# A change to a kernel

A Trainium2 kernel in Tile for eight cores. Each change is traced through the code before it is run; then its result is given, and at the end why.

## The inputs

From the reference program:

~~~python
kernel_name = 'mk_early_fusion_d1_tok_img1024_r4_2694e1'
~~~

The reference program's inputs, by name, type and shape, before any split over the cores:

~~~text
x: bfloat16 [8, 128, 128, 3]
txt: bfloat16 [8, 128, 256]
L0_tok_W: bfloat16 [768, 256]
L0_attn_Wq: bfloat16 [256, 256]
L0_attn_gq: bfloat16 [256]
L0_attn_bq: bfloat16 [256]
L0_attn_Wk: bfloat16 [256, 256]
L0_attn_gk: bfloat16 [256]
L0_attn_bk: bfloat16 [256]
L0_attn_Wv: bfloat16 [256, 256]
L0_attn_gv: bfloat16 [256]
L0_attn_bv: bfloat16 [256]
L0_attn_Wp: bfloat16 [256, 256]
L0_attn_bp: bfloat16 [256]
L0_ffn_W_fc: bfloat16 [1024, 256]
L0_ffn_ln_w: bfloat16 [1024]
L0_ffn_ln_b: bfloat16 [1024]
L0_ffn_W_proj: bfloat16 [256, 1024]
~~~

## The kernel

This version passes the check below.

~~~python
import contextlib
from concourse import mybir, masks
BF = mybir.dt.bfloat16
F32 = mybir.dt.float32
ALU = mybir.AluOpType
ACT = mybir.ActivationFunctionType
AX = mybir.AxisListType
ET = mybir.EngineType
B = ("core_a", "core_b", "hbm")
NH = 1024
P = 96
def input_shard_spec():
    return {
        "x": (B, None, None, None),
        "txt": (B, None, None),
        "L0_ffn_W_fc": (B, None),
        "L0_ffn_W_proj": (None, B),
        "L0_ffn_ln_w": (B,),
        "L0_ffn_ln_b": (B,),
    }
def kernel(tc, ins, outs):
    nc = tc.nc
    out = outs[0]
    V, S, G, T, SP = nc.vector, nc.scalar, nc.gpsimd, nc.tensor, nc.sync
    with contextlib.ExitStack() as es:
        sb = es.enter_context(tc.sbuf_pool(name="sb", bufs=1))
        tp = es.enter_context(tc.psum_pool(name="tp", bufs=2))
        mm = es.enter_context(tc.psum_pool(name="mm", bufs=2))
        big = es.enter_context(tc.psum_pool(name="big", bufs=3))
        st = es.enter_context(tc.psum_pool(name="st", bufs=1))
        es.enter_context(tc.manual_schedule(engines={ET.PE, ET.Activation, ET.DVE, ET.Pool, ET.SP}))
        x_sb = sb.tile([128, 512], BF, name="x_sb")
        wt = sb.tile([112, 8, 256], BF, name="wt")
        hA = sb.tile([P, 256], BF, name="hA")
        hB = sb.tile([P, 256], BF, name="hB")
        wn = sb.tile([128, 4, 2, 256], BF, name="wn")
        wfc = sb.tile([128, 256], BF, name="wfc")
        wpj = sb.tile([128, 2, 128], BF, name="wpj")
        vl = sb.tile([32, 128], BF, name="vl")
        vb = sb.tile([32, 128], BF, name="vb")
        bp = sb.tile([P, 256], BF, name="bp")
        junk = sb.tile([128, 256], BF, name="junk")
        eps = sb.tile([128, 1], F32, name="eps")
        V.memset(junk[:], 0.0)
        V.memset(eps[:], 1e-5)
        scr = sb.tile([128, 1], F32, name="scr")
        S.activation(scr[:], eps[:], ACT.Sqrt)
        V.memset(x_sb[:, 0:64], 0.0)
        V.memset(x_sb[:, 448:512], 0.0)
        V.memset(wt[0:16], 0.0)
        V.memset(vl[:], 0.0)
        V.memset(vb[:], 0.0)
        SP.dma_start(out=x_sb[:, 64:448], in_=ins["x"][0].rearrange("p w c -> p (w c)"))
        SP.dma_start(out=wt[16:112], in_=ins["L0_tok_W"].rearrange("(g p) h -> p g h", g=8))
        SP.dma_start(out=hB[:], in_=ins["txt"][0, 32:128])
        SP.dma_start(out=hA[64:96], in_=ins["txt"][0, 0:32])
        SP.dma_start(out=wfc[:], in_=ins["L0_ffn_W_fc"][:, :])
        SP.dma_start(out=wpj[:], in_=ins["L0_ffn_W_proj"].rearrange("(k p) h -> p k h", p=128))
        for i, n in enumerate("qkv"):
            SP.dma_start(out=wn[:, i], in_=ins["L0_attn_W" + n].rearrange("(k p) d -> p k d", p=128))
        for i, n in enumerate(("ffn_ln_w", "ffn_ln_b")):
            SP.dma_start(out=vl[i:i + 1], in_=ins["L0_" + n].rearrange("(k p) -> k p", p=128))
        for i, n in enumerate(("gq", "gk", "gv", "bq", "bk", "bv")):
            SP.dma_start(out=vb[2 * i:2 * i + 2], in_=ins["L0_attn_" + n].rearrange("(k p) -> k p", p=128))
        SP.dma_start(out=wn[:, 3], in_=ins["L0_attn_Wp"].rearrange("(k p) d -> p k d", p=128))
        SP.dma_start(out=bp[:], in_=ins["L0_attn_bp"].rearrange("(o d) -> o d", o=1).broadcast_to([P, 256]))
        ident = sb.tile([128, 128], BF, name="ident")
        masks.make_identity(nc, ident[:])
        stt = st.tile([128, 512], F32, name="st")
        def warm(n):
            for _ in range(n):
                T.matmul(stt[:, 256:512], junk[:, 0:128], junk[:], start=True, stop=True)
        perm = sb.tile([128, 2, 8, 8], BF, name="perm")
        V.tensor_copy(perm[:], ident[:].rearrange("p (i g t) -> p t g i", g=8, t=2))
        xT = sb.tile([128, 9 * 64], BF, name="xT")
        V.memset(xT[:, 512:576], 0.0)
        ones_f = sb.tile([128, 128], F32, name="ones_f")
        V.memset(ones_f[:], 1.0)
        ones_b = sb.tile([128, 1], BF, name="ones_b")
        V.memset(ones_b[:], 1.0)
        flo = sb.tile([128, 1], F32, name="flo")
        V.memset(flo[:], 0.5e-6 / 8)
        mhalf = sb.tile([128, 6], F32, name="mhalf")
        V.memset(mhalf[:], -0.5)
        gs = sb.tile([128, 8, 2], F32, name="gs")
        bs = sb.tile([128, 8, 12], F32, name="bs")
        wg = sb.tile([128, 8, 516], BF, name="wg")
        fg = [sb.tile([P, 8, 256], BF, name="fg%d" % c) for c in range(2)]
        cc_es = contextlib.ExitStack()
        cc = cc_es.enter_context(tc.collective(
            replica_groups=[list(range(8))],
            shared_outs=[gs[:], bs[:], wg[:], fg[0][:], fg[1][:]], sems=5))
        bmask = sb.tile([128, 2, 128], BF, name="bmask")
        G.memset(bmask[:], 0.25)
        bm3 = bmask[:].rearrange("p a (j e) -> p a j e", e=16)
        G.affine_select(out=bm3, in_=bm3, pattern=[[0, 2], [-16, 8], [0, 16]], compare_op=ALU.is_ge, fill=0.0,
                        base=0, channel_multiplier=1)
        G.affine_select(out=bm3, in_=bm3, pattern=[[0, 2], [16, 8], [0, 16]], compare_op=ALU.is_ge, fill=0.0,
                        base=15, channel_multiplier=-1)
        xnT = sb.tile([128, 2, 2 * P], BF, name="xnT")
        s6 = sb.tile([P, 4, 6], F32, name="s6")
        mv = sb.tile([P, 4, 2], F32, name="mv")
        rs = sb.tile([P, 4], F32, name="rs")
        sd = sb.tile([P, 4], F32, name="sd")
        xn = sb.tile([P, 4, 256], BF, name="xn")
        def ln_scale(i):
            V.bn_aggr(mv[:, i], s6[:, i])
            S.activation(sd[:, i:i + 1], mv[:, i, 1:2], ACT.Sqrt, bias=eps[:P])
            V.reciprocal(rs[:, i:i + 1], sd[:, i:i + 1])
        def ln_apply(src, i):
            V.tensor_scalar(xn[:, i], src, mv[:, i, 0:1], rs[:, i:i + 1], op0=ALU.subtract, op1=ALU.mult)
        def ln_T(p, i):
            for k in range(2):
                T.transpose(p[:, k], xn[:, i, k * 128:(k + 1) * 128], ident[:P, :P])
        warm(9)
        for t in range(2):
            p = tp.tile([128, 8, 64], F32, name="tp")
            pv = p[:].rearrange("c g (i j) -> c g i j", j=8)
            for j in range(8):
                c0 = 64 + 48 * j - (16, 64)[t]
                T.matmul(pv[:, :, :, j], x_sb[:, c0:c0 + 128], perm[:, t], start=True, stop=True)
            sl = slice(64 * t, 64 * t + 64)
            for h in range(2):
                (V.tensor_copy if t == 0 else S.copy)(
                    xT[sl, 256 * h:256 * h + 256], p[sl, 4 * h:4 * h + 4].rearrange("c g k -> c (g k)"))
        warm(3)
        hp = mm.tile([P, 256], F32, name="mm")
        for g in range(8):
            T.matmul(hp[:], xT[0:112, g * 64:g * 64 + P], wt[:, g], start=(g == 0), stop=(g == 7))
        V.bn_stats(s6[:, 1], hB[:])
        ln_scale(1)
        ln_apply(hB[:], 1)
        V.bn_stats(s6[64:96, 0], hA[64:96])
        pB = mm.tile([128, 2, P], BF, name="mm")
        ln_T(pB, 1)
        gl = sb.tile([128, 2], F32, name="gl")
        ab = sb.tile([128, 256], BF, name="ab")
        S.activation(ab[:], wfc[:], ACT.Abs, accum_out=gl[:, 0:1])
        S.activation(ab[:], wpj[:].rearrange("p k h -> p (k h)"), ACT.Abs, accum_out=gl[:, 1:2])
        cc.remote_dma_broadcast_einops(gs[:], gl[:], remote_sem=cc.sems[0], repeat="R p f -> S p R f")
        cc.wait_inc(cc.sems[0], 16, acquire=[gs[:]])
        wT = sb.tile([128, 4, 2, 256], BF, name="wT")
        def w_T(w, pool, name, copy):
            p = pool.tile([128, 2, 256], BF, name=name)
            for k in range(2):
                for eb in range(2):
                    T.transpose(p[:, k, eb * 128:(eb + 1) * 128],
                                wn[:, w, eb, k * 128:(k + 1) * 128], ident[:])
            return lambda: copy(wT[:, w], p[:])
        ev_q = w_T(0, tp, "tp", S.copy)
        ev_k = w_T(1, tp, "tp", S.copy)
        ev_v = w_T(2, big, "big", V.tensor_copy)
        qkv = [big.tile([128, 2, 2 * P], F32, name="big") for _ in range(3)]
        bst = sb.tile([128, 4, 2, 6], F32, name="bst")
        bl = sb.tile([128, 12], F32, name="bl")
        def qkv_mm(w, eb, c):
            for k in range(2):
                T.matmul(qkv[w][:, eb, c * P:(c + 1) * P], wT[:, w, k, eb * 128:(eb + 1) * 128],
                         xnT[:, k, c * P:(c + 1) * P], start=(k == 0), stop=(k == 1))
        def qkv_st(j, c):
            V.bn_stats(bst[:, j, c], qkv[j // 2][:, j % 2, c * P:(c + 1) * P])
        ev_q()
        V.bn_stats(s6[0:64, 0], hp[0:64])
        V.bn_aggr(mv[:, 0], s6[:, 0])
        S.activation(sd[:, 0:1], mv[:, 0, 1:2], ACT.Sqrt, bias=eps[:P])
        S.copy(hA[0:64], hp[0:64])
        ev_k()
        V.tensor_copy(xnT[:, :, P:2 * P], pB[:])
        V.reciprocal(rs[:, 0:1], sd[:, 0:1])
        qkv_mm(0, 0, 1)
        qkv_mm(0, 1, 1)
        qkv_st(0, 1)
        ln_apply(hA[:], 0)
        ev_v()
        pA = mm.tile([128, 2, P], BF, name="mm")
        ln_T(pA, 0)
        V.tensor_copy(xnT[:, :, 0:P], pA[:])
        T.matmul(stt[:, 0:16], ones_f[:], gs[:].rearrange("p r f -> p (r f)"), start=True, stop=True)
        qkv_mm(1, 0, 1)
        qkv_mm(1, 1, 1)
        qkv_mm(2, 0, 1)
        qkv_mm(2, 1, 1)
        for j in (1, 2, 3):
            qkv_st(j, 1)
        th = sb.tile([128, 2, 8], F32, name="th")
        tpos = sb.tile([128, 2], F32, name="tpos")
        tneg = sb.tile([128, 2], F32, name="tneg")
        for i in range(2):
            S.activation(th[:, i], stt[:, 0:16].rearrange("p (r f) -> p f r", f=2)[:, i], ACT.Identity,
                         scale=0.5 / (256 * NH), bias=flo[:], accum_out=tpos[:, i:i + 1])
        S.mul(tneg[:], tpos[:], -1.0)
        for w, eb in ((2, 0), (0, 0), (1, 0), (2, 1), (0, 1), (1, 1)):
            qkv_mm(w, eb, 0)
        sq = sb.tile([128, 4, 2 * P], BF, name="sq")
        for eb in range(2):
            S.activation(sq[:, 2 * eb], qkv[2][:, eb], ACT.Identity, scale=1.0 / 48, accum_out=bl[:, 4 + eb:5 + eb])
            S.activation(sq[:, 2 * eb + 1], qkv[2][:, eb], ACT.Square, scale=48.0 ** -0.5,
                         accum_out=bl[:, 10 + eb:11 + eb])
        S.activation(scr[:], eps[:], ACT.Sigmoid)
        for j in (0, 2, 1, 3):
            qkv_st(j, 0)
        bview = bst[:].rearrange("p j c (h t) -> p t (j c h)", t=3)
        e2 = sb.tile([128, 16], F32, name="e2")
        V.tensor_mul(e2[:], bview[:, 1], bview[:, 1])
        V.tensor_reduce(bl[:, 0:4], bview[:, 1].rearrange("p (j q) -> p j q", q=4), axis=AX.X, op=ALU.add)
        V.scalar_tensor_tensor(e2[:], bview[:, 2], 1.0 / 48, e2[:], op0=ALU.mult, op1=ALU.add)
        V.tensor_reduce(bl[:, 6:10], e2[:].rearrange("p (j q) -> p j q", q=4), axis=AX.X, op=ALU.add)
        cc.remote_dma_broadcast_einops(bs[:], bl[:], remote_sem=cc.sems[1], repeat="R p f -> S p R f")
        cc.wait_inc(cc.sems[1], 16, acquire=[bs[:]])
        vp = tp.tile([128, 2, 32], BF, name="tp")
        T.transpose(vp[:, 0], vl[:], ident[:32, :32])
        T.transpose(vp[:, 1], vb[:], ident[:32, :32])
        w_T(3, tp, "tp", S.copy)()
        py = [mm.tile([P, 256], F32, name="mm") for _ in range(2)]
        for c, h in enumerate((hA, hB)):
            T.matmul(py[c][:], ident[:P, :P], h[:], start=True, stop=False)
            T.matmul(py[c][:], ident[:P, :P], bp[:], start=False, stop=False)
        lnv = sb.tile([128, 2], F32, name="lnv")
        V.tensor_scalar(lnv[:, 0:1], vp[:, 0, 0:1], NH ** 0.5, None, op0=ALU.mult)
        lnvb = sb.tile([128, 2], BF, name="lnvb")
        V.tensor_copy(lnvb[:, 0:1], lnv[:, 0:1])
        V.tensor_copy(lnvb[:, 1:2], vp[:, 0, 1:2])
        qn = sb.tile([128, 2, 256], BF, name="qn")
        qb = sb.tile([128, 2, 256], BF, name="qb")
        ws = (wfc[:], wpj[:].rearrange("p k h -> p (k h)"))
        def q_lo(i):
            V.tensor_scalar(qb[:, i], ws[i], tneg[:, i:i + 1], None, op0=ALU.is_lt)
        def q_hi(i):
            V.scalar_tensor_tensor(qn[:, i], ws[i], tpos[:, i:i + 1], qb[:, i], op0=ALU.is_gt, op1=ALU.subtract)
        q_lo(0)
        q_lo(1)
        q_hi(0)
        q_hi(1)
        warm(3)
        gm = sb.tile([128, 2, 6], F32, name="gm")
        V.tensor_scalar(gm[:, 0], vp[:, 1, 0:6], 4.0 * 32 ** 0.5, None, op0=ALU.mult)
        b4 = sb.tile([128, 6], F32, name="b4")
        V.tensor_scalar(b4[:], vp[:, 1, 6:12], 4.0, -4.0, op0=ALU.mult, op1=ALU.add)
        qp = [tp.tile([128, 2, 128], BF, name="tp") for _ in range(2)]
        def q_T(i):
            for k in range(2):
                T.transpose(qp[i][:, k], qn[:, i, k * 128:(k + 1) * 128], ident[:])
        qT = sb.tile([128, 516], BF, name="qT")
        qpT = sb.tile([128, 256], BF, name="qpT")
        q_T(0)
        S.copy(qT[:, 0:256], qp[0][:].rearrange("p a b -> p (a b)"))
        q_T(1)
        qps = qp[1][:].rearrange("p a b -> p (a b)")
        S.copy(qpT[:], qps)
        S.activation(qT[:, 256:512], qps, ACT.Copy, scale=lnv[:, 0:1])
        for k in range(2):
            T.matmul(stt[:, 16 + 2 * k:18 + 2 * k], qpT[:, k * 128:(k + 1) * 128], lnvb[:], start=True, stop=True)
        S.copy(qT[:, 512:516], stt[:, 16:20])
        bsum = sb.tile([128, 2, 6], F32, name="bsum")
        for i in range(2):
            V.tensor_reduce(bsum[:, i], bs[:, :, 6 * i:6 * i + 6].rearrange("p r b -> p b r"), axis=AX.X, op=ALU.add)
        bv = sb.tile([128, 6], F32, name="bv")
        V.scalar_tensor_tensor(bv[:], bsum[:, 0], 1.0 / 32, bsum[:, 0], op0=ALU.mult, op1=ALU.mult)
        V.tensor_sub(bv[:], bsum[:, 1], bv[:])
        V.tensor_scalar(bv[:], bv[:], 0.0, 32e-5, op0=ALU.max, op1=ALU.add)
        br = sb.tile([128, 6], F32, name="br")
        for js in (slice(4, 6), slice(0, 4)):
            G.tensor_tensor(br[:, js], bv[:, js], mhalf[:, js], op=ALU.pow)
        V.scalar_tensor_tensor(gm[:, 1], bsum[:, 0], 1.0 / 32, gm[:, 0], op0=ALU.mult, op1=ALU.mult)
        sc = sb.tile([128, 2, 6], F32, name="sc")
        bi = sb.tile([128, 6], F32, name="bi")
        def coef(js, n):
            V.tensor_mul(sc[:, :, js], gm[:, :, js], br[:, js].unsqueeze(1).broadcast_to([128, 2, n]))
            V.tensor_sub(bi[:, js], b4[:, js], sc[:, 1, js])
        coef(slice(4, 6), 2)
        cc.remote_dma_broadcast_einops(wg[:], qT[:], remote_sem=cc.sems[2], repeat="R p f -> S p R f")
        cc.wait_inc(cc.sems[2], 16, acquire=[wg[:]])
        coef(slice(0, 4), 4)
        vT = sb.tile([128, 2, 2 * P], BF, name="vT")
        qs = sb.tile([128, 2, 2 * P], BF, name="qs")
        ks = sb.tile([128, 2, 2 * P], BF, name="ks")
        vs = sb.tile([P, 2, 2, 128], BF, name="vs")
        vv = sb.tile([128, 2, 128], BF, name="vv")
        M = sb.tile([128, 2, 256], BF, name="M")
        qk = sb.tile([128, 2, 2 * P], BF, name="qk")
        def sig(d, w, eb):
            j = 2 * w + eb
            S.activation(d[:, eb], qkv[w][:, eb], ACT.Sigmoid, bias=bi[:, j:j + 1], scale=sc[:, 0, j:j + 1])
        warm(5)
        pt = [tp.tile([P, 2, 128], BF, name="tp") for _ in range(2)]
        pm = []
        for eb in range(2):
            sig(vT, 2, eb)
            for c in range(2):
                T.transpose(pt[eb][:, c], vT[:, eb, c * P:(c + 1) * P], ident[:])
            V.tensor_copy(vs[:, eb], pt[eb][:])
        for eb in range(2):
            sig(qs, 0, eb)
            sig(ks, 1, eb)
        for eb in range(2):
            for c in range(2):
                T.matmul(stt[:, 128 * eb:128 * eb + 128], vs[:, eb, c], vs[:, eb, c], start=(c == 0), stop=(c == 1))
            V.tensor_mul(vv[:, eb], stt[:, 128 * eb:128 * eb + 128], bmask[:, eb])
        for eb in range(2):
            pm.append(tp.tile([128, 256], F32, name="tp"))
            T.matmul(pm[eb][:], vv[:, eb], wT[:, 3, eb], start=True, stop=True)
            if eb == 0:
                V.tensor_copy(M[:, 0], pm[0][:])
                V.tensor_mul(qk[:, 0], qs[:, 0], ks[:, 0])
                V.tensor_mul(qk[:, 1], qs[:, 1], ks[:, 1])
            else:
                S.copy(M[:, 1], pm[1][:])
        for eb in range(2):
            for c in range(2):
                T.matmul(py[c][:], qk[:, eb, c * P:(c + 1) * P], M[:, eb], start=False, stop=(eb == 1))
        S.activation(scr[:], eps[:], ACT.Sqrt)
        warm(2)
        x2T = sb.tile([128, 2, 2 * P], BF, name="x2T")
        ubf = sb.tile([128, 4], F32, name="ubf")
        ubc = sb.tile([128, 2, 4], BF, name="ubc")
        V.bn_stats(s6[:, 2], py[0][:])
        V.bn_aggr(mv[:, 2], s6[:, 2])
        S.activation(sd[:, 2:3], mv[:, 2, 1:2], ACT.Sqrt, bias=eps[:P])
        V.bn_stats(s6[:, 3], py[1][:])
        V.reciprocal(rs[:, 2:3], sd[:, 2:3])
        V.bn_aggr(mv[:, 3], s6[:, 3])
        S.activation(sd[:, 3:4], mv[:, 3, 1:2], ACT.Sqrt, bias=eps[:P])
        ln_apply(py[0][:], 2)
        V.reciprocal(rs[:, 3:4], sd[:, 3:4])
        S.activation(scr[:], eps[:], ACT.Gelu)
        V.tensor_reduce(ubf[:], wg[:, :, 512:516].rearrange("p r f -> p f r"), axis=AX.X, op=ALU.add)
        G.tensor_copy(ubc[:, 0], ubf[:])
        G.tensor_sub(ubc[:, 1], ubf[:], ubc[:, 0])
        ln_apply(py[1][:], 3)
        warm(4)
        p2 = [tp.tile([128, 2, P], BF, name="tp") for _ in range(2)]
        for c in range(2):
            ln_T(p2[c], 2 + c)
            V.tensor_copy(x2T[:, :, c * P:(c + 1) * P], p2[c][:])
        hb = sb.tile([P, 2, 256], F32, name="hb")
        g = sb.tile([128, 8, 2 * P], BF, name="g")
        g2 = sb.tile([128, 8, 2 * P], BF, name="g2")
        pg = []
        pu = tp.tile([P, 4, 128], F32, name="tp")
        def rows():
            for q, s_ in enumerate((0, 2, 1, 3)):
                for i in range(2):
                    T.matmul(pu[:, q], ubc[:, i, s_:s_ + 1].broadcast_to([128, P]), ident[:],
                             start=(i == 0), stop=(i == 1))
        def ffn1(c):
            cs = slice(c * P, (c + 1) * P)
            for j4 in range(2):
                pf = big.tile([128, 4, P], F32, name="big")
                for i in range(4):
                    for k in range(2):
                        T.matmul(pf[:, i], wg[:, 4 * j4 + i, k * 128:(k + 1) * 128], x2T[:, k, cs],
                                 start=(k == 0), stop=(k == 1))
                js = slice(4 * j4, 4 * j4 + 4)
                S.activation(g[:, js, cs], pf[:], ACT.Gelu)
        def squares(c):
            cs = slice(c * P, (c + 1) * P)
            for j4 in range(2):
                js = slice(4 * j4, 4 * j4 + 4)
                V.tensor_mul(g2[:, js, cs], g[:, js, cs], g[:, js, cs])
        ss = []
        def ffn_stats(c):
            cs = slice(c * P, (c + 1) * P)
            ss.append((tp, big)[c].tile([P, 2], F32, name=("tp", "big")[c]))
            for f, src in enumerate((g, g2)):
                for j in range(8):
                    T.matmul(ss[c][:, f:f + 1], src[:, j, cs], ones_b[:], start=(j == 0), stop=(j == 7))
        def ffn2(c):
            cs = slice(c * P, (c + 1) * P)
            pg.append(mm.tile([P, 256], F32, name="mm"))
            for j in range(8):
                T.matmul(pg[c][:], g[:, j, cs], wg[:, j, 256:512], start=(j == 0), stop=(j == 7))
        mg = sb.tile([P, 2], F32, name="mg")
        vg = sb.tile([P, 2], F32, name="vg")
        rg = sb.tile([P, 2], F32, name="rg")
        f1 = sb.tile([P, 2, 256], F32, name="f1")
        f2 = sb.tile([P, 2, 256], BF, name="f2")
        def ffn_var(c):
            c1 = slice(c, c + 1)
            V.tensor_scalar(mg[:, c1], ss[c][:, 0:1], -1.0 / NH, None, op0=ALU.mult)
            V.tensor_scalar(vg[:, c1], ss[c][:, 0:1], mg[:, c1], ss[c][:, 1:2], op0=ALU.mult, op1=ALU.add)
            V.tensor_scalar(vg[:, c1], vg[:, c1], 0.0, NH * 1e-5, op0=ALU.max, op1=ALU.add)
            G.tensor_tensor(rg[:, c1], vg[:, c1], mhalf[:P, c1], op=ALU.pow)
        def ffn_f1(c):
            V.scalar_tensor_tensor(f1[:, c], ub[:, 0:256], mg[:, c:c + 1], pg[c][:],
                                   op0=ALU.mult, op1=ALU.add)
        def ffn_out(c):
            V.scalar_tensor_tensor(f2[:, c], f1[:, c], rg[:, c:c + 1], hb[:, c], op0=ALU.mult, op1=ALU.add)
            cc.remote_dma_broadcast_einops(fg[c][:], f2[:, c], remote_sem=cc.sems[3 + c], repeat="R p f -> S p R f")
            cc.wait_inc(cc.sems[3 + c], 16, acquire=[fg[c][:]])
        rows()
        ub = sb.tile([P, 512], F32, name="ub")
        S.copy(ub[:], pu[:].rearrange("p a b -> p (a b)"))
        ffn1(0)
        ffn1(1)
        for c in range(2):
            V.tensor_add(hb[:, c], py[c][:], ub[:, 256:512])
        squares(0)
        squares(1)
        ffn_stats(0)
        ffn2(0)
        ffn_var(0)
        ffn_stats(1)
        ffn2(1)
        ffn_f1(0)
        ffn_out(0)
        ffn_var(1)
        ffn_f1(1)
        ffn_out(1)
        cc_es.close()
        for c in range(2):
            SP.dma_start(out=out[:, c * P:(c + 1) * P, :].rearrange("r p f -> p r f"), in_=fg[c][:])
~~~

## The check

Each version is built for the chip and then run in the instruction-level simulator with its race detector on. The run must end, and the outputs must be finite and agree with the reference within bounds. A version can fail by a data race, a semaphore race, a deadlock, NaN or inf, wrong values, a read of memory that it has not written, or a refusal by the build. The simulator fills memory that was never written with NaN and refuses most reads of bytes that still belong to an earlier tile. Tile gives a tile its slot at its first write; tiles of one tag take their slots in the order in which the code first writes them, while other ready work may be reordered; a deadlock over slots is found when the kernel is built.

## Change 1, to the kernel above

~~~diff
--- before.py
+++ after.py
@@ -84,7 +84,7 @@
         V.memset(mhalf[:], -0.5)
         gs = sb.tile([128, 8, 2], F32, name="gs")
         bs = sb.tile([128, 8, 12], F32, name="bs")
-        wg = sb.tile([128, 8, 516], BF, name="wg")
+        wg = sb.tile([128, 8, 518], BF, name="wg")
         fg = [sb.tile([P, 8, 256], BF, name="fg%d" % c) for c in range(2)]
         cc_es = contextlib.ExitStack()
         cc = cc_es.enter_context(tc.collective(
@@ -159,28 +159,26 @@
                          xnT[:, k, c * P:(c + 1) * P], start=(k == 0), stop=(k == 1))
         def qkv_st(j, c):
             V.bn_stats(bst[:, j, c], qkv[j // 2][:, j % 2, c * P:(c + 1) * P])
-        ev_q()
         V.bn_stats(s6[0:64, 0], hp[0:64])
         V.bn_aggr(mv[:, 0], s6[:, 0])
         S.activation(sd[:, 0:1], mv[:, 0, 1:2], ACT.Sqrt, bias=eps[:P])
         S.copy(hA[0:64], hp[0:64])
+        ev_q()
         ev_k()
         V.tensor_copy(xnT[:, :, P:2 * P], pB[:])
         V.reciprocal(rs[:, 0:1], sd[:, 0:1])
         qkv_mm(0, 0, 1)
         qkv_mm(0, 1, 1)
-        qkv_st(0, 1)
         ln_apply(hA[:], 0)
         ev_v()
         pA = mm.tile([128, 2, P], BF, name="mm")
         ln_T(pA, 0)
         V.tensor_copy(xnT[:, :, 0:P], pA[:])
         T.matmul(stt[:, 0:16], ones_f[:], gs[:].rearrange("p r f -> p (r f)"), start=True, stop=True)
-        qkv_mm(1, 0, 1)
-        qkv_mm(1, 1, 1)
-        qkv_mm(2, 0, 1)
-        qkv_mm(2, 1, 1)
-        for j in (1, 2, 3):
+        for w, eb, c in ((2, 0, 1), (2, 1, 1), (2, 0, 0), (2, 1, 0), (1, 0, 1), (1, 1, 1),
+                         (0, 0, 0), (0, 1, 0), (1, 0, 0), (1, 1, 0)):
+            qkv_mm(w, eb, c)
+        for j in range(4):
             qkv_st(j, 1)
         th = sb.tile([128, 2, 8], F32, name="th")
         tpos = sb.tile([128, 2], F32, name="tpos")
@@ -189,15 +187,12 @@
             S.activation(th[:, i], stt[:, 0:16].rearrange("p (r f) -> p f r", f=2)[:, i], ACT.Identity,
                          scale=0.5 / (256 * NH), bias=flo[:], accum_out=tpos[:, i:i + 1])
         S.mul(tneg[:], tpos[:], -1.0)
-        for w, eb in ((2, 0), (0, 0), (1, 0), (2, 1), (0, 1), (1, 1)):
-            qkv_mm(w, eb, 0)
         sq = sb.tile([128, 4, 2 * P], BF, name="sq")
         for eb in range(2):
             S.activation(sq[:, 2 * eb], qkv[2][:, eb], ACT.Identity, scale=1.0 / 48, accum_out=bl[:, 4 + eb:5 + eb])
             S.activation(sq[:, 2 * eb + 1], qkv[2][:, eb], ACT.Square, scale=48.0 ** -0.5,
                          accum_out=bl[:, 10 + eb:11 + eb])
-        S.activation(scr[:], eps[:], ACT.Sigmoid)
-        for j in (0, 2, 1, 3):
+        for j in range(4):
             qkv_st(j, 0)
         bview = bst[:].rearrange("p j c (h t) -> p t (j c h)", t=3)
         e2 = sb.tile([128, 16], F32, name="e2")
@@ -210,16 +205,21 @@
         vp = tp.tile([128, 2, 32], BF, name="tp")
         T.transpose(vp[:, 0], vl[:], ident[:32, :32])
         T.transpose(vp[:, 1], vb[:], ident[:32, :32])
-        w_T(3, tp, "tp", S.copy)()
+        ev_p = w_T(3, tp, "tp", V.tensor_copy)
         py = [mm.tile([P, 256], F32, name="mm") for _ in range(2)]
         for c, h in enumerate((hA, hB)):
             T.matmul(py[c][:], ident[:P, :P], h[:], start=True, stop=False)
             T.matmul(py[c][:], ident[:P, :P], bp[:], start=False, stop=False)
-        lnv = sb.tile([128, 2], F32, name="lnv")
-        V.tensor_scalar(lnv[:, 0:1], vp[:, 0, 0:1], NH ** 0.5, None, op0=ALU.mult)
+        lnv = sb.tile([128, 1], F32, name="lnv")
         lnvb = sb.tile([128, 2], BF, name="lnvb")
-        V.tensor_copy(lnvb[:, 0:1], lnv[:, 0:1])
-        V.tensor_copy(lnvb[:, 1:2], vp[:, 0, 1:2])
+        gm = sb.tile([128, 2, 6], F32, name="gm")
+        b4 = sb.tile([128, 6], F32, name="b4")
+        S.mul(lnv[:], vp[:, 0, 0:1], NH ** 0.5)
+        S.mul(lnvb[:, 0:1], vp[:, 0, 0:1], NH ** 0.5)
+        S.copy(lnvb[:, 1:2], vp[:, 0, 1:2])
+        S.mul(gm[:, 0], vp[:, 1, 0:6], 4.0 * 32 ** 0.5)
+        S.activation(b4[:], vp[:, 1, 6:12], ACT.Copy, scale=4.0, bias=-4.0)
+        S.activation(scr[:], eps[:], ACT.Sigmoid)
         qn = sb.tile([128, 2, 256], BF, name="qn")
         qb = sb.tile([128, 2, 256], BF, name="qb")
         ws = (wfc[:], wpj[:].rearrange("p k h -> p (k h)"))
@@ -230,27 +230,11 @@
         q_lo(0)
         q_lo(1)
         q_hi(0)
-        q_hi(1)
-        warm(3)
-        gm = sb.tile([128, 2, 6], F32, name="gm")
-        V.tensor_scalar(gm[:, 0], vp[:, 1, 0:6], 4.0 * 32 ** 0.5, None, op0=ALU.mult)
-        b4 = sb.tile([128, 6], F32, name="b4")
-        V.tensor_scalar(b4[:], vp[:, 1, 6:12], 4.0, -4.0, op0=ALU.mult, op1=ALU.add)
+        warm(8)
         qp = [tp.tile([128, 2, 128], BF, name="tp") for _ in range(2)]
         def q_T(i):
             for k in range(2):
                 T.transpose(qp[i][:, k], qn[:, i, k * 128:(k + 1) * 128], ident[:])
-        qT = sb.tile([128, 516], BF, name="qT")
-        qpT = sb.tile([128, 256], BF, name="qpT")
-        q_T(0)
-        S.copy(qT[:, 0:256], qp[0][:].rearrange("p a b -> p (a b)"))
-        q_T(1)
-        qps = qp[1][:].rearrange("p a b -> p (a b)")
-        S.copy(qpT[:], qps)
-        S.activation(qT[:, 256:512], qps, ACT.Copy, scale=lnv[:, 0:1])
-        for k in range(2):
-            T.matmul(stt[:, 16 + 2 * k:18 + 2 * k], qpT[:, k * 128:(k + 1) * 128], lnvb[:], start=True, stop=True)
-        S.copy(qT[:, 512:516], stt[:, 16:20])
         bsum = sb.tile([128, 2, 6], F32, name="bsum")
         for i in range(2):
             V.tensor_reduce(bsum[:, i], bs[:, :, 6 * i:6 * i + 6].rearrange("p r b -> p b r"), axis=AX.X, op=ALU.add)
@@ -262,6 +246,22 @@
         for js in (slice(4, 6), slice(0, 4)):
             G.tensor_tensor(br[:, js], bv[:, js], mhalf[:, js], op=ALU.pow)
         V.scalar_tensor_tensor(gm[:, 1], bsum[:, 0], 1.0 / 32, gm[:, 0], op0=ALU.mult, op1=ALU.mult)
+        q_hi(1)
+        ev_p()
+        qT = sb.tile([128, 518], BF, name="qT")
+        qpT = sb.tile([128, 256], BF, name="qpT")
+        G.memset(qT[:, 512:513], 1.0)
+        q_T(0)
+        S.copy(qT[:, 0:256], qp[0][:].rearrange("p a b -> p (a b)"))
+        warm(4)
+        q_T(1)
+        qps = qp[1][:].rearrange("p a b -> p (a b)")
+        S.copy(qpT[:], qps)
+        S.activation(qT[:, 256:512], qps, ACT.Copy, scale=lnv[:])
+        for k in range(2):
+            T.matmul(stt[:, 16 + 2 * k:18 + 2 * k], qpT[:, k * 128:(k + 1) * 128], lnvb[:], start=True, stop=True)
+        S.copy(qT[:, 513:517], stt[:, 16:20])
+        warm(2)
         sc = sb.tile([128, 2, 6], F32, name="sc")
         bi = sb.tile([128, 6], F32, name="bi")
         def coef(js, n):
@@ -281,7 +281,6 @@
         def sig(d, w, eb):
             j = 2 * w + eb
             S.activation(d[:, eb], qkv[w][:, eb], ACT.Sigmoid, bias=bi[:, j:j + 1], scale=sc[:, 0, j:j + 1])
-        warm(5)
         pt = [tp.tile([P, 2, 128], BF, name="tp") for _ in range(2)]
         pm = []
         for eb in range(2):
@@ -296,12 +295,13 @@
             for c in range(2):
                 T.matmul(stt[:, 128 * eb:128 * eb + 128], vs[:, eb, c], vs[:, eb, c], start=(c == 0), stop=(c == 1))
             V.tensor_mul(vv[:, eb], stt[:, 128 * eb:128 * eb + 128], bmask[:, eb])
+            if eb == 0:
+                V.tensor_mul(qk[:, 0], qs[:, 0], ks[:, 0])
         for eb in range(2):
             pm.append(tp.tile([128, 256], F32, name="tp"))
             T.matmul(pm[eb][:], vv[:, eb], wT[:, 3, eb], start=True, stop=True)
             if eb == 0:
                 V.tensor_copy(M[:, 0], pm[0][:])
-                V.tensor_mul(qk[:, 0], qs[:, 0], ks[:, 0])
                 V.tensor_mul(qk[:, 1], qs[:, 1], ks[:, 1])
             else:
                 S.copy(M[:, 1], pm[1][:])
@@ -309,7 +309,6 @@
             for c in range(2):
                 T.matmul(py[c][:], qk[:, eb, c * P:(c + 1) * P], M[:, eb], start=False, stop=(eb == 1))
         S.activation(scr[:], eps[:], ACT.Sqrt)
-        warm(2)
         x2T = sb.tile([128, 2, 2 * P], BF, name="x2T")
         ubf = sb.tile([128, 4], F32, name="ubf")
         ubc = sb.tile([128, 2, 4], BF, name="ubc")
@@ -320,18 +319,21 @@
         V.reciprocal(rs[:, 2:3], sd[:, 2:3])
         V.bn_aggr(mv[:, 3], s6[:, 3])
         S.activation(sd[:, 3:4], mv[:, 3, 1:2], ACT.Sqrt, bias=eps[:P])
+        V.tensor_reduce(ubf[:], wg[:, :, 513:517].rearrange("p r f -> p f r"), axis=AX.X, op=ALU.add)
+        G.tensor_copy(ubc[:, 0], ubf[:])
+        G.tensor_sub(ubc[:, 1], ubf[:], ubc[:, 0])
         ln_apply(py[0][:], 2)
         V.reciprocal(rs[:, 3:4], sd[:, 3:4])
         S.activation(scr[:], eps[:], ACT.Gelu)
-        V.tensor_reduce(ubf[:], wg[:, :, 512:516].rearrange("p r f -> p f r"), axis=AX.X, op=ALU.add)
-        G.tensor_copy(ubc[:, 0], ubf[:])
-        G.tensor_sub(ubc[:, 1], ubf[:], ubc[:, 0])
-        ln_apply(py[1][:], 3)
-        warm(4)
+        warm(7)
+        def half(k):
+            ks_ = slice(128 * k, 128 * k + 128)
+            V.tensor_scalar(xn[:, 3, ks_], py[1][:, ks_], mv[:, 3, 0:1], rs[:, 3:4], op0=ALU.subtract, op1=ALU.mult)
+        half(0)
         p2 = [tp.tile([128, 2, P], BF, name="tp") for _ in range(2)]
-        for c in range(2):
-            ln_T(p2[c], 2 + c)
-            V.tensor_copy(x2T[:, :, c * P:(c + 1) * P], p2[c][:])
+        ln_T(p2[0], 2)
+        V.tensor_copy(x2T[:, :, 0:P], p2[0][:])
+        half(1)
         hb = sb.tile([P, 2, 256], F32, name="hb")
         g = sb.tile([128, 8, 2 * P], BF, name="g")
         g2 = sb.tile([128, 8, 2 * P], BF, name="g2")
@@ -342,9 +344,9 @@
                 for i in range(2):
                     T.matmul(pu[:, q], ubc[:, i, s_:s_ + 1].broadcast_to([128, P]), ident[:],
                              start=(i == 0), stop=(i == 1))
-        def ffn1(c):
+        def ffn1(c, j4):
             cs = slice(c * P, (c + 1) * P)
-            for j4 in range(2):
+            if True:
                 pf = big.tile([128, 4, P], F32, name="big")
                 for i in range(4):
                     for k in range(2):
@@ -360,15 +362,14 @@
         ss = []
         def ffn_stats(c):
             cs = slice(c * P, (c + 1) * P)
-            ss.append((tp, big)[c].tile([P, 2], F32, name=("tp", "big")[c]))
-            for f, src in enumerate((g, g2)):
-                for j in range(8):
-                    T.matmul(ss[c][:, f:f + 1], src[:, j, cs], ones_b[:], start=(j == 0), stop=(j == 7))
+            ss.append((tp, big)[c].tile([P, 1], F32, name=("tp", "big")[c]))
+            for j in range(8):
+                T.matmul(ss[c][:], g2[:, j, cs], ones_b[:], start=(j == 0), stop=(j == 7))
         def ffn2(c):
             cs = slice(c * P, (c + 1) * P)
-            pg.append(mm.tile([P, 256], F32, name="mm"))
+            pg.append(mm.tile([P, 257], F32, name="mm"))
             for j in range(8):
-                T.matmul(pg[c][:], g[:, j, cs], wg[:, j, 256:512], start=(j == 0), stop=(j == 7))
+                T.matmul(pg[c][:], g[:, j, cs], wg[:, j, 256:513], start=(j == 0), stop=(j == 7))
         mg = sb.tile([P, 2], F32, name="mg")
         vg = sb.tile([P, 2], F32, name="vg")
         rg = sb.tile([P, 2], F32, name="rg")
@@ -376,32 +377,36 @@
         f2 = sb.tile([P, 2, 256], BF, name="f2")
         def ffn_var(c):
             c1 = slice(c, c + 1)
-            V.tensor_scalar(mg[:, c1], ss[c][:, 0:1], -1.0 / NH, None, op0=ALU.mult)
-            V.tensor_scalar(vg[:, c1], ss[c][:, 0:1], mg[:, c1], ss[c][:, 1:2], op0=ALU.mult, op1=ALU.add)
+            V.tensor_scalar(mg[:, c1], pg[c][:, 256:257], -1.0 / NH, None, op0=ALU.mult)
+            V.tensor_scalar(vg[:, c1], pg[c][:, 256:257], mg[:, c1], ss[c][:], op0=ALU.mult, op1=ALU.add)
             V.tensor_scalar(vg[:, c1], vg[:, c1], 0.0, NH * 1e-5, op0=ALU.max, op1=ALU.add)
             G.tensor_tensor(rg[:, c1], vg[:, c1], mhalf[:P, c1], op=ALU.pow)
         def ffn_f1(c):
-            V.scalar_tensor_tensor(f1[:, c], ub[:, 0:256], mg[:, c:c + 1], pg[c][:],
+            V.scalar_tensor_tensor(f1[:, c], ub[:, 0:256], mg[:, c:c + 1], pg[c][:, 0:256],
                                    op0=ALU.mult, op1=ALU.add)
         def ffn_out(c):
             V.scalar_tensor_tensor(f2[:, c], f1[:, c], rg[:, c:c + 1], hb[:, c], op0=ALU.mult, op1=ALU.add)
             cc.remote_dma_broadcast_einops(fg[c][:], f2[:, c], remote_sem=cc.sems[3 + c], repeat="R p f -> S p R f")
             cc.wait_inc(cc.sems[3 + c], 16, acquire=[fg[c][:]])
+        ffn1(0, 0)
+        ln_T(p2[1], 3)
+        V.tensor_copy(x2T[:, :, P:2 * P], p2[1][:])
+        ffn1(0, 1)
         rows()
         ub = sb.tile([P, 512], F32, name="ub")
         S.copy(ub[:], pu[:].rearrange("p a b -> p (a b)"))
-        ffn1(0)
-        ffn1(1)
+        ffn1(1, 0)
+        ffn1(1, 1)
+        squares(0)
         for c in range(2):
             V.tensor_add(hb[:, c], py[c][:], ub[:, 256:512])
-        squares(0)
         squares(1)
+        ffn2(0)
         ffn_stats(0)
-        ffn2(0)
         ffn_var(0)
+        ffn_f1(0)
+        ffn2(1)
         ffn_stats(1)
-        ffn2(1)
-        ffn_f1(0)
         ffn_out(0)
         ffn_var(1)
         ffn_f1(1)
~~~

### Trace

1. Inventory of the diff, in order.
 - `wg` grows from 516 to 518 columns per rank (SBUF, shared out of `cc`).
 - `ev_q()` moves below the `hA` copy on ScalarE. The early `qkv_st(0, 1)` goes.
 - The QKV matmuls are reordered (tag `big`), and `qkv_st` runs over `range(4)` twice. The first Sigmoid preload goes.
 - `w_T(3, ...)` becomes a deferred `ev_p` on VectorE. `lnv`, `lnvb`, `gm[:, 0]` and `b4` come from ScalarE, followed by the Sigmoid preload.
 - The `qT` block moves below the `br` pow. `qT` becomes `[128, 518]`, with a Pool memset of column 512 and the copy at 513:517. `q_hi(1)` moves too, and the warm counts change.
 - The product `qk[:, 0]` moves earlier. `ubf` reads columns 513:517 and moves earlier.
 - `ln_apply(py[1][:], 3)` splits into `half(0)` and `half(1)`. `ffn1` takes `(c, j4)`, and `ln_T(p2[1], 3)` follows `ffn1(0, 0)`.
 - `pg` becomes `[P, 257]` against `wg[:, j, 256:513]`. `ss` keeps one column, and the tail is reordered.

2. Width of `wg`. It grows by 8 × 2 × 2 = 32 bytes per partition, and `qT` by 4. The growth is small, so no sum is needed. The pattern `"R p f -> S p R f"` takes f = 518 on both sides, so the shapes match.

3. Early ScalarE order. `S.activation(sd[:, 0:1]...)` needs `mv[:, 0]`, which needs `hp`. The `hp` matmuls precede `w_T` on PE, so `ev_q` waiting behind them forms no cycle. `qkv_mm(0, 0, 1)` waits for `ev_q`'s write of `wT[:, 0]` and for the copy of `pB`, both issued above it.

4. Tag `big`, three slots. First writes run: transposed V weight, `qkv[0]`, then `qkv[2]`, then `qkv[1]`. The list comprehension creates them as 0, 1, 2; does the new order break the slots? A slot comes with the first write: V weight slot 0, `qkv[0]` slot 1, `qkv[2]` slot 2. `qkv[1]` takes slot 0 after `ev_v()`, which stands earlier on VectorE and needs only PE transposes. The suspicion closes there.

5. Accumulation in these banks. Each group is k = 0 with `start`, then k = 1 with `stop`, before the next group in that bank. A later `start` clears bits, not data, as the Trainium skill's PSUM page says, so the finished columns survive. All twelve (w, eb, c) triples are covered: (0,0,1) and (0,1,1) early, then the ten listed. `qkv_st` covers j = 0..3 for c = 1 and c = 0, so `bst` is fully written; `bl` columns 0:4, 4:6, 6:10 and 10:12 are as well.

6. Tag `tp`, two slots, first writes: p0, p1, q, k, vp, Wp, qp0, qp1, pt0, pt1, pm0, pm1, p2_0, p2_1, pu, ss0. qp0 needs vp released. Its readers are the five new ScalarE lines, which need only the two transposes. qp1 needs Wp released by `ev_p()`. That stands on VectorE before `q_T(1)`, behind the `bs` reductions; the `bs` traffic depends on `bl`, sent earlier, not on `qT`. No cycle. p2_1 needs pm1 released by `S.copy(M[:, 1], ...)`, pu needs the `x2T[:, :, 0:P]` copy, and ss0 needs the `x2T[:, :, P:2 * P]` copy. All are issued earlier.

7. New ScalarE operands. They read bf16 `vp` from PSUM and write SBUF, which is legal for ScalarE. `lnvb[:, 0:1]` rounds the same product to bf16. `b4` is Copy of 4·x − 4, per the formula `func(scale * in + bias)` with immediates. `gm[:, 0]` keeps its factor, and `gm[:, 1]` reads it later. `lnv[:]` is `[128, 1]`, a valid pointer scale.

8. `stt` bank. PE writes 0:16; `th` reads it on ScalarE. Columns 16:20 are written by two single matmuls and copied to `qT[:, 513:517]`. The warm matmuls write 256:512 and clear bits only, and no group is open in that bank across a warm call. The later pairs at 128·eb are start then stop. This closes.

9. Filling of `qT`, column by column. `S.copy(qT[:, 0:256], ...)` writes 0..255. `S.activation(qT[:, 256:512], ...)` writes 256..511. `G.memset(qT[:, 512:513], 1.0)` writes 512. `S.copy(qT[:, 513:517], stt[:, 16:20])` writes 513..516. The tile is `[128, 518]`, so its last index is 517. Does any line write column 517? No: no memset of the whole tile exists, and `qT` is a single allocation under its own name in `sb` with `bufs=1`.

10. Reader of that column. `cc.remote_dma_broadcast_einops(wg[:], qT[:], ...)` reads all of `qT[:]`, 518 columns, on 128 partitions. The last bf16 of each row, byte 1034 and 1035, was never written and holds the simulator's NaN. In the passing version the same sweep gives 0:256, 256:512 and 512:516 of 516, with no gap. The pad is therefore read by the DMA and lands in `wg[:, r, 517]` for r = 0..7.

11. Does the pad reach arithmetic? `wg` is read at 0:256, 256:513 and 513:517; 517 is read by none. The outputs therefore stay finite. The exposure is the DMA's own read, which the check names as a failure: a read of memory the version has not written.

12. FFN tail. Column 512 is 1.0 for every rank, so `pg[:, 256]` is the sum of g over 8 × 128 = 1024 units, the former `ss[:, 0]`. `vg` = s·(−s/NH) + Σg², unchanged. 257 fp32 are 1028 bytes, inside one 2 KiB bank. `ss[c][:]` is a pointer scalar beside the PSUM input `pg`, and the PSUM page says pointer scalars do not count towards the one-PSUM-input limit.

13. Tag `mm`: pg0 needs py0 released and pg1 needs py1. The last readers are the two `V.tensor_add(hb[:, c], ...)`, placed before `squares(1)`. They wait for `ub`, copied on ScalarE after `ffn1(0, 1)`, and that needs only `rows()`, earlier on PE. `half(0)` and `half(1)` both precede `ln_T(p2[1], 3)`. `ffn1(0, 0)` reads only columns 0:P of `x2T`, written before it. This closes.

14. Moved `qk[:, 0]` product: `qs[:, 0]` and `ks[:, 0]` come from ScalarE sigmoids that do not wait on this VectorE line. `ubf` now precedes `ln_apply(py[0][:], 2)`; `wg` arrives from sends already issued on every core, so no circular wait appears.

15. Weighing. Slots, banks, semaphores and values all close. One fault remains and holds on every schedule: the broadcast of `qT[:]` reads column 517 without a writer. Its NaN goes no further than an unused column of `wg`, so wrong output values are not expected. The forecast is a refusal at the read of unwritten bytes; the remaining doubt is whether a pure data move of an unused pad is flagged.

Verdict before the run: it reads memory that it has not written, or goes out of bounds (chance of passing: 30 in 100).

### Result

The version read memory that it had not written, or went out of bounds.

~~~text
concourse.bass_interp.WorkerFailure: Worker process crashed during simulation: 2 (exit code 1), 3 (exit code 1), 4 (exit code 1), 7 (exit code 1), 8 (exit code 1)
Worker 2 raised RuntimeError: Attempt to read data for sbuf tensor qT_383 (id: 57) accessed memory that's partially uninitialized
(The other workers' errors are in this exception's `raised`, and on stderr.)
~~~

## Trying a fix

Steps 9 and 10 found this fault. The message's sbuf tensor `qT_383` is the `[128, 518]` tile `qT`, "partially uninitialized" in column 517, which the broadcast into `wg` reads. The printed text names worker 2's error only; the other crashed workers likely met the same read.

~~~diff
--- before.py
+++ after.py
@@ -251,5 +251,5 @@
         qT = sb.tile([128, 518], BF, name="qT")
         qpT = sb.tile([128, 256], BF, name="qpT")
-        G.memset(qT[:, 512:513], 1.0)
+        G.memset(qT[:, 512:518], 1.0)
         q_T(0)
         S.copy(qT[:, 0:256], qp[0][:].rearrange("p a b -> p (a b)"))
~~~

The memset now writes columns 512 to 517, and the later `S.copy` replaces 513 to 516, so all 518 columns have a writer. The new overlap is a Pool write before a ScalarE write, which Tile orders. Column 517 becomes 1.0 and is read by no arithmetic; space is unchanged. The remaining risk is a fault in the reordered tail, hidden until now by the early stop. Chance of passing: 90 in 100.

The patched version passed the check.

The run confirms that with column 517 written the whole version passes, though the patched version was not run on a chip. The patch gives the pad a value but only quiets the check: outputs are computed as before. It adds one small order, the copy to 513:517 after the wider memset, and gives up nothing of the change. That the other workers met the same read was a guess at lines not printed.

## Why change 1 failed

The rule comes from the check: a read of memory never written can fail a version, and here it does, even though it is only a data move. Before the change, three writers covered exactly the 516 columns that were sent, so the whole-tile send was safe.

By the code, the pad reaches no arithmetic. A chip would copy whatever bytes lie there into an unused column, so only the checker objects (not run on a chip).

The trace in hindsight. The forecast was right, and steps 9 and 10 decided it. The result settles the doubt in step 15: a data move of an unused pad is flagged.

The patched version keeps all the reorderings, so the orders of `big`, `tp` and `mm` in steps 4, 6 and 13 met no fault in the simulator. The trace did not follow the later `big` tiles, `pf` and the second `ss`, which the same pass covers. No second fault showed.

To carry over. When a change widens a tile that is sent whole, check that the column ranges of its writers together cover every column of the new width, because a pad column that no arithmetic reads still fails this check when the broadcast reads it.
